# A change to a kernel

A Trainium2 kernel in raw Bass. Each change is traced through the code before it is run; then its result is given, and at the end why.

## The inputs

From the reference program:

~~~python
kernel_name = 'mk_prb_d2_jaxref_r8_9ec310'
~~~

The reference program's inputs, by name, type and shape:

~~~text
L0_attn_x: float32 [2, 1024, 128]
L0_attn_wq: float32 [128, 128]
L0_attn_wk: float32 [128, 128]
L0_attn_wv: float32 [128, 128]
L0_attn_wgq: float32 [128, 64]
L0_attn_wgk: float32 [128, 64]
L0_attn_wgv: float32 [128, 64]
L0_attn_r_out_w: float32 [64, 128]
L0_attn_gate_local_w: float32 [16, 8]
L0_attn_gate_remote_w: float32 [16, 8]
L0_attn_w_out: float32 [128, 128]
L0_ffn_wg: float32 [128, 8]
L0_ffn_w1: float32 [8, 128, 512]
L0_ffn_b1: float32 [8, 512]
L0_ffn_w2: float32 [8, 512, 128]
L0_ffn_b2: float32 [8, 128]
L1_attn_Wq: float32 [128, 128]
L1_attn_bq: float32 [128]
L1_attn_Wk: float32 [128, 128]
L1_attn_bk: float32 [128]
L1_attn_Wv: float32 [128, 128]
L1_attn_bv: float32 [128]
L1_attn_Wo: float32 [128, 128]
L1_attn_bo: float32 [128]
L1_ffn_Wgate: float32 [128, 8]
L1_ffn_bgate: float32 [8]
L1_ffn_W1: float32 [8, 128, 256]
L1_ffn_b1: float32 [8, 256]
L1_ffn_W2: float32 [8, 128, 256]
L1_ffn_b2: float32 [8, 256]
L1_ffn_Wg: float32 [8, 256, 256]
L1_ffn_bg: float32 [8, 256]
L1_ffn_Wl: float32 [8, 256, 256]
L1_ffn_bl: float32 [8, 256]
L1_ffn_W3: float32 [8, 256, 128]
L1_ffn_b3: float32 [8, 128]
~~~

## The kernel

This version passes the check below. Parts that the changes do not touch are left out, as marked.

~~~python
from contextlib import ExitStack
import numpy as np
import concourse.bass as bass
from concourse import mybir
F32 = mybir.dt.float32
BF16 = mybir.dt.bfloat16
I32 = mybir.dt.int32
U32 = mybir.dt.uint32
ALU = mybir.AluOpType
ACT = mybir.ActivationFunctionType
X = mybir.AxisListType.X
P = 128
B, S = 2, 1024
N = B * S
T = N // P
E = 8
WIN = 32
NLAT = 64
CH = 256
NCH = S // CH
NC = B * NCH
NB = CH // WIN
NP2 = NB // 2
UL, UG = NP2, CH // P
U = UL + UG
NU = NC * U
HD = 8
HG = 4
LH = 8
REPS = (8, 4, 2, 2)
NQ = N // 512
WARM = {"scores": 4, "values": 3, "last_chunk": 4, "norm": 15, "start": 8, "turn_x": 2, "turn_x1": 5, "routing": 20,
        "features": 5, "after_inverse": 4, "inverse_step": 4, "mix": 5}
NH = P // HD
VW = HD + 1
NEG = -1e30
F0 = 512
CAP = N // E
J0 = E * CAP // P
F1 = 256
J1 = 2 * N // P + E - 1
W12, WGL, W3 = 2 * F1, 4 * F1, 2 * P
BIAS1 = 4 * F1 + P
WS = W3
NBC = 4 * F1 // P
FFN0_AFTER = 3
NWE = 3
WEIGHTS = ["wq", "wk", "wv", "wout", "rout", "Wq", "Wk", "Wv", "Wo"]
COL = {name: 128 * i for i, name in enumerate(WEIGHTS)}
# ... lines 50 to 53 left out
NW = at
CF = {}
# ... lines 56 to 60 left out
NCF = at
CB = {}
# ... lines 63 to 66 left out
NCB = at
def constants():
# ... lines 69 to 82 left out
    f["trash0"] = N + P * np.arange(J0)[None] + p[:, None]
    f["trash1"] = 2 * N + P * np.arange(J1)[None] + p[:, None]
    f["reset"] = np.broadcast_to(np.arange(P) % T != 0, (P, P))
    f["thresholds"] = np.broadcast_to(P * np.arange(16), (P, 16))
    f["thresholds_one"] = np.ones((P, E))
    f["part"] = p[:, None]
    f["hi"] = np.broadcast_to(1 + np.arange(2 * T), (P, 2 * T))
    b = {"before": p[:, None] < p[None], "ones": np.ones((P, P)), "iota": np.broadcast_to(p, (P, P))}
    i = p[:, None] % WIN
    b["spread"] = p[:, None] == p[None] % WIN
    j = np.arange(64)[None]
    local = (j > i) & (j <= i + WIN)
    b["local"] = np.where(np.tile(local, (1, 8)), 0, NEG)
    b["first"] = np.where(np.tile(np.concatenate([local & (j >= WIN), local], 1), (1, 4)), 0, NEG)
    cf, cb = np.zeros((P, NCF), np.float32), np.zeros((P, NCB), mybir.dt.np(BF16))
    for src, dst, cols in ((f, cf, CF), (b, cb, CB)):
        for k, v in src.items():
            dst[:, cols[k]:cols[k] + v.shape[1]] = v
    return cf, cb
class Steps:
    def __init__(self, eng, sem):
        self.eng, self.sem, self.n, self.base = eng, sem, 0, 0
    def __call__(self, ins):
        self.mark(ins)
        self.wait()
    def mark(self, ins):
        ins.then_inc(self.sem, 1)
        self.n += 1
    def wait(self, back=0):
        self.eng.wait_ge(self.sem, self.base + (self.n - back))
def turns(eng, step, peel, trips, unroll, total):
    for i in range(peel):
        step(0, i, True)
    with eng.Fori(0, trips) as q:
        for k in range(peel, peel + unroll):
            step(q, k, False)
    for i in range(peel + trips * unroll, total):
        step(0, i, True)
def tile_turns(eng, step):
    turns(eng, step, 4, 8, 4, J1 + 4)
def expert_reader(eng, te):
    loaded = {}
    def expert_of(q, k):
        key = (id(q), k)
        if key not in loaded:
            loaded[key] = (q, eng.value_load(te[0:1, bass.ds(4 * q + k, 1)], min_val=0, max_val=E - 1))
        return loaded[key][1]
    return expert_of
def program(nc, ins, out):
    ctx = ExitStack()
    def sb(name, shape, dt=F32):
        return ctx.enter_context(nc.sbuf_tensor(name, shape, dt))
    def sem(name):
        return ctx.enter_context(nc.semaphore(name))
    def dram(name, rows):
        return nc.dram_tensor(name, [rows, P], F32, kind="Internal").ap()
    xn0_rows, xn1_rows = dram("xn0_rows", N), dram("xn1_rows", N)
    y0_rows = dram("y0_rows", N + J0 * P)
    y1_rows = dram("y1_rows", 2 * N + J1 * P)
    with ctx:
        wts, cf, cb = sb("wts", [P, NW]), sb("cf", [P, NCF]), sb("cb", [P, NCB], BF16)
        rows1 = sb("rows1", [P, 3 * P + E])
        x = sb("x", [P, T, P])
        xn = sb("xn", [P, T, P])
        xnT = sb("xnT", [P, B, WIN + S])
        stats, mv, var, sq, rstd = sb("stats", [P, T, 6]), sb("mv", [P, T, 2]), sb("var", [P, T]), sb("sq", [P, T]), sb("rstd", [P, T])
        shift_by = sb("shift_by", [P, T])
        gate_w = sb("gate_w", [P, 2, P])
        lg, oh, oh2 = sb("lg", [P, T, E]), sb("oh", [P, T, E]), sb("oh2", [P, T, E])
        ta, tb = sb("ta", [P, T, E]), sb("tb", [P, T, E])
# ... lines 153 to 158 left out
        slot, lo, hi = sb("slot", [P, 2, T]), sb("lo", [P, 2, T]), sb("hi", [P, 2, T])
        slot_i, lo_i, hi_i = sb("slot_i", [P, 2, T], I32), sb("lo_i", [P, 2, T], I32), sb("hi_i", [P, 2, T], I32)
        is_lo = sb("is_lo", [P, T, P], BF16)
        is_hi = sb("is_hi", [P, 2 * T, J1])
# ... lines 163 to 165 left out
        passed = sb("passed", [P, J1, E])
        te_f, te = sb("te_f", [P, J1]), sb("te", [P, J1], I32)
        inv, ra, rb = sb("inv", [P, 2, J1]), sb("ra", [P, J1]), sb("rb", [P, J1])
        rocc = sb("rocc", [P, J1])
        from0, to0 = sb("from0", [P, J0], I32), sb("to0", [P, J0], I32)
        from1, to1 = sb("from1", [P, J1], I32), sb("to1", [P, J1], I32)
        xw, sumT = sb("xw", [P, NB, 2 * WIN]), sb("sumT", [P, B, NLAT])
        qT, kT, gkgv = sb("qT", [P, 2, CH]), sb("kT", [P, WIN + CH]), sb("gkgv", [P, 80])
        rout1, sumR = sb("rout1", [P, P]), sb("sumR", [P, P])
        shared = sb("shared", [P, 15520])
        w1s = sb("w1s", [P, E, WS])
        off = [0]
        def part(*dims):
            n, at = int(np.prod(dims)), off[0]
            off[0] += n
            return shared[:, at:at + n]
        qd_flat, kd_flat, vd_flat = part(2, NB, HG, WIN), part(2, 4, WIN + CH), part(2, NP2, 4, P)
        qd = qd_flat.rearrange("p (r b h i) -> p r b h i", r=2, b=NB, h=HG)
        kd = kd_flat.rearrange("p (r u s) -> p r u s", r=2, u=4)
        vd = vd_flat.rearrange("p (r g c) -> p r g c", r=2, c=P)
        att_flat, attT_flat = part(NB, 4, HD), part(NB, WIN)
        shifted, probT = (part(2, 512).rearrange("p (r n) -> p r n", r=2) for _ in range(2))
        oall_flat = part(NB, 4, 33)
        oall = oall_flat.rearrange("p (g c) -> p g c", c=33)
        gqx = part(S)
        gkd_flat = part(LH, NLAT)
        gkd = gkd_flat.rearrange("p (h n) -> p h n", h=LH)
        gvd_flat = part(7, P)
        gvd = {8: gvd_flat[:, 0:P], 4: gvd_flat[:, P:3 * P], 2: gvd_flat[:, 3 * P:]}
        tg = part(2, 2, CH).rearrange("p (r a c) -> p r a c", r=2, a=2)
        rmax, rsum = sb("rmax", [P, 2, 8]), sb("rsum", [P, NB * 4])
        rrem, remn, remT = sb("rrem", [P, LH]), sb("remn", [P, P]), sb("remT", [P, P])
        near, mix = sb("near", [P, CH]), sb("mix", [P, CH])
        we = sb("we", [P, NWE, 2 * F0 + 4])
        b2e = sb("b2e", [P, NWE, P])
        rows0, xgT = sb("rows0", [P, J0, P]), sb("xgT", [P, 2 * P])
        xg, ysb = rows0[:, 0:4, :], rows0[:, 4:8, :]
        hT = sb("hT", [P, 4, 2 * P])
        kexp, kf = sb("kexp", [P, 4, P]), sb("kf", [P, 4, P])
        vf = sb("vf", [P, 4, P + 1])
        bk_parts, bk_high, bk_mid = (sb(n, [P, P], BF16) for n in ("bk_parts", "bk_high", "bk_mid"))
        kvx, ksum = sb("kvx", [P, B, P + NH]), sb("ksum", [P, B])
        qe, qf0, qf1, at1, aT = (sb(n, [P, 512]) for n in ("qe", "qf0", "qf1", "at1", "aT"))
        den, rden = sb("den", [P, 2, 2 * NH]), sb("rden", [P, 2, 2 * NH])
        xtT = sb("xtT", [P, 2, P])
        b3rows, brow, bcol = sb("b3rows", [P, E, P]), sb("brow", [E * NBC, P]), sb("bcol", [P, E * NBC])
        w12b = shared[:, 0:4 * W12].rearrange("p (r c) -> p r c", r=4)
        wglb = shared[:, 4 * W12:4 * W12 + 4 * WGL].rearrange("p (r c) -> p r c", r=4)
        h2b, zT2 = kexp[:].rearrange("p (r a) d -> p r a d", r=2), kf[:].rearrange("p (r a) d -> p r a d", r=2)
        zeros = qe
        sil2, oT2 = at1[:].rearrange("p (r a d) -> p r a d", r=2, a=2), aT[:].rearrange("p (r a d) -> p r a d", r=2, a=2)
        bank = [ctx.enter_context(nc.psum_tensor(f"bank{i}", [P, 512], F32)) for i in range(8)]
        q_bank, num_bank, qf = (bank[6], bank[5]), (bank[7], bank[0]), (qf0, qf1)
        hidden_bank = (2, 3, 4, 5)
        def w(name, width=P):
            return wts[:, COL[name]:COL[name] + width]
        def c(name, width):
            return cf[:, CF[name]:CF[name] + width]
        def cbf(name, width, start=0):
            return cb[:, CB[name] + start:CB[name] + start + width]
        ident = c("ident", P)
        s_x = [sem(f"x_in{i}") for i in range(4)]
        s_cf, s_cb, s_wts, s_rows1 = sem("f32_constants_in"), sem("bf16_constants_in"), sem("weights_in"), sem("rows1_in")
        s_w1, s_rstd, s_xn2 = sem("w1_in"), sem("rstd_ready"), sem("xn_ready_by_act")
        dve_own, pool_own = sem("dve_own"), sem("pool_own")
        s_zero, s_y0z, s_xn, s_xt, s_xTs, s_xnd = (sem(n) for n in (
            "buffers_filled", "y0_zeroed", "xn_ready", "x_turned", "xnT_ready", "xn_in_dram"))
        s_lg, s_gin, s_gexp, s_cnt, s_pos, s_posread, s_islo, s_inv, s_route = (sem(n) for n in (
            "logits", "gate_in", "gate_exp", "choices_ready", "positions", "positions_read", "is_lo_ready", "inverse",
            "routed"))
        s_gatew, s_rout1, s_const, s_preset = sem("gate_w_ready"), sem("rout1_in"), sem("latent_constants"), sem("buffers_preset")
        s_xw, s_sum, s_q, s_k, s_v, s_gates = (sem(n) for n in (
            "xw_ready", "sums_ready", "queries_made", "keys_made", "values_made", "gates_made"))
        s_qT, s_gq, s_kT, s_gkgv, s_vd, s_tg = (sem(n) for n in (
            "qT_ready", "gq_ready", "kT_ready", "gkgv_ready", "vd_ready", "tanh_ready"))
        s_qd, s_kd, s_gkd, s_gvd = (sem(n) for n in ("qd_ready", "kd_ready", "gkd_ready", "gvd_ready"))
        s_S, s_max, s_sub, s_tr, s_exp, s_pv, s_ol, s_or = (sem(n) for n in (
            "scores", "maxima", "shifted", "shifted_turned", "probT_ready", "weighted", "local_out", "remote_out"))
        s_att, s_attT, s_near, s_rrem, s_remt, s_remT, s_rem, s_mixr, s_mix, s_proj, s_x1 = (sem(n) for n in (
            "att_ready", "attT_ready", "near_ready", "remote_sums", "remote_turned", "remT_ready", "remote_made", "remote_gated", "mixed", "projected", "x_added"))
        s_lgread, s_invread = sem("logits_read"), sem("inverse_read")
        s_we = [sem(f"we_in{i}") for i in range(NWE)]
        s_rows0 = [sem(f"rows0_in{e}") for e in range(E)]
        s_xg = [sem(f"rows_in{i}") for i in range(4)]
        s_ys = [sem(f"rows_out{i}") for i in range(4)]
        s_tx, s_xgT, s_h, s_gelu, s_y, s_ysb = (sem(n) for n in (
            "rows_turned", "rowsT_ready", "hidden", "gelu_done", "y_made", "y_ready"))
        s_y0 = [sem(f"y0_back{i}") for i in range(4)]
        s_parts = sem("bk_parts_ready")
        s_stats, s_last_quarter = sem("statistics_ready"), sem("last_quarter_added")
        s_hit, s_ids = sem("slot_tile_hit"), sem("high_parts_ready")
        s_bo, s_kv, s_kexp, s_vf, s_kmin, s_kf, s_kvsum, s_kvx = (sem(n) for n in (
            "bo_added", "kv_made", "kexp_ready", "vf_ready", "kexp_clipped", "kf_ready", "kv_summed", "kvx_ready"))
        s_qp, s_qe, s_qf, s_num, s_at, s_aTt, s_aT, s_o1, s_x2 = (sem(n) for n in (
            "q1_made", "qe_ready", "qf_ready", "num_made", "at_ready", "at_turned", "aT_ready", "att1_made", "x2_added"))
        t_x, t_xTs, t_h, t_h2, t_z, t_g, t_gb, t_sil, t_o, t_oT, t_oTs, t_y, t_ysb = (
            sem("t_" + n) for n in ("x", "xTs", "h", "h2", "z", "g", "gb", "sil", "o", "oT", "oTs", "y", "ysb"))
        s_w12, s_wgl = [sem(f"w12_in{i}") for i in range(4)], [sem(f"wgl_in{i}") for i in range(4)]
        s_brow, s_b3, s_bT, s_bcol = sem("bias_rows_in"), sem("b3_in"), sem("biases_turned"), sem("bias_columns")
        s_te = sem("tile_experts")
        s_yk = [sem(f"y1_back{i}") for i in range(4)]
        s_second, s_res, s_out = sem("second_shares"), sem("result"), sem("out_done")
        block = ctx.enter_context(nc.Block())
        def gv_parts(n):
            return sum(LH // REPS[i % NCH] for i in range(n))
        def ids_of(layer):
            n, width = ((T, J0), (2 * T, J1))[layer]
            return ids[:].rearrange("p n a j -> p (n a j)")[:, 0:n * 2 * width].rearrange("p (n a j) -> p n a j", n=n, a=2)
        def x_tile_T(t):
            b, o = divmod(t * P, S)
            return xnT[:, b, WIN + o:WIN + o + P]
        @block.sync
        def _(sp):
            xv = ins["x"].rearrange("(t p) d -> p t d", p=P)
            for i in range(4):
                sp.dma_start(x[:, 4 * i:4 * i + 4, :], xv[:, 4 * i:4 * i + 4, :]).then_inc(s_x[i], 16)
            sp.dma_start(cf[:], ins["cf"]).then_inc(s_cf, 16)
            sp.dma_start(cb[:], ins["cb"]).then_inc(s_cb, 16)
            sp.dma_start(wts[:], ins["wts"]).then_inc(s_wts, 16)
            rout = ins["wts"][:, COL["rout"]:COL["rout"] + P]
# ... lines 286 to 306 left out
            for k in range(4):
                sp.wait_ge(s_ys[k], 16 * (J0 // 4))
            yd = y0_rows[0:N, :].rearrange("(t p) d -> p t d", p=P)
            for i in range(4):
                sp.dma_start(xn[:, 4 * i:4 * i + 4, :], yd[:, 4 * i:4 * i + 4, :]).then_inc(s_y0[i], 16)
            xd = xn1_rows.rearrange("(t p) d -> p t d", p=P)
            for i in range(4):
                sp.wait_ge(s_xn, 4 + i + 1)
# ... lines 315 to 317 left out
            expert_of = expert_reader(sp, te)
            def stream(q, k, single):
                i = 4 * q + k
                if single and k >= J1:
                    return
                e = expert_of(q, k)
                if not single or k >= 4:
                    sp.wait_ge(t_h, i - 3)
                sp.dma_start(w12b[:, k % 4, :], ins["w1s"].rearrange("p e c -> p (e c)")[:, bass.ds(e * (W12 + WGL + W3), W12)]).then_inc(s_w12[k % 4], 16)
                if not single or k >= 4:
                    sp.wait_ge(t_g, i - 3)
                sp.dma_start(wglb[:, k % 4, :], ins["w1s"].rearrange("p e c -> p (e c)")[:, bass.ds(e * (W12 + WGL + W3) + W12, WGL)]).then_inc(s_wgl[k % 4], 16)
            tile_turns(sp, stream)
            for k in range(4):
                sp.wait_ge(s_ys[k], 16 * (J0 // 4 + (J1 - k + 3) // 4))
            yd = y1_rows[0:2 * N, :].rearrange("(k t p) d -> k p t d", k=2, p=P)
            for i in range(4):
                b, o = divmod(512 * i, S)
# ... lines 336 to 346 left out
        def _(pool):
# ... lines 348 to 372 left out
            def windows(n):
                b, start = n // NCH, n % NCH * CH
                if n:
                    pool.wait_ge(s_v, n)
                for half in range(2):
                    src = xnT[:, b, start + WIN * half:start + WIN * half + CH]
                    pool.tensor_copy(xw[:, :, WIN * half:WIN * half + WIN], src.rearrange("p (b i) -> p b i", i=WIN)).then_inc(s_xw, 1)
            def split_heads(n):
                r = n % 2
                pool.wait_ge(s_qT, n + 1)
                if n >= 2:
                    pool.wait_ge(s_S, U * (n - 2) + UL)
                for hh in range(HG):
                    pool.tensor_scalar(qd[:, r, :, hh, :], qT[:, r, :].rearrange("p (b i) -> p b i", i=WIN), c("mine", 4)[:, hh:hh + 1], None,
                                       ALU.mult).then_inc(s_qd, 1)
                pool.wait_ge(s_kT, n + 1)
                for u in range(4):
                    pool.tensor_scalar(kd[:, r, u, :], kT[:], c("mine_u", 4)[:, u:u + 1], None, ALU.mult).then_inc(s_kd, 1)
            def latent_keys(n):
                at = n % NCH * 16
                pool.wait_ge(s_gkgv, n + 1)
                pool.tensor_tensor(gkd[0:64, :, at:at + 16], gkgv[0:64, 0:16].unsqueeze(1).broadcast_to([64, LH, 16]),
                                   c("gk_head", LH)[0:64].unsqueeze(2).broadcast_to([64, LH, 16]), ALU.mult).then_inc(s_gkd, 1)
            def latent_values(n):
                reps = REPS[n % NCH]
                if n:
                    pool.wait_ge(s_pv, U * n)
                for g in range(LH // reps):
                    o = gvd[reps][:, P * g:P * g + 9 * reps].rearrange("p (r o) -> p r o", o=9)[:, :, 0:HD]
                    v_ = gkgv[:, 16 + HD * reps * g:16 + HD * reps * (g + 1)].rearrange("p (r d) -> p r d", d=HD)
                    pool.tensor_tensor(o, v_, c(f"rep{reps}", reps).unsqueeze(2).broadcast_to([P, reps, HD]), ALU.mult).then_inc(s_gvd, 1)
            def rows_of(j):
                pool.indirect_dma_start(
                    out=rows0[:, j, :], out_offset=None, in_=xn0_rows,
                    in_offset=bass.IndirectOffsetOnAxis(ap=from0[:, j:j + 1].bitcast(U32), axis=0)
                ).then_inc(s_rows0[j // 2], 16)
            def rows_back(j):
                pool.wait_ge(s_ysb, j + 1)
                pool.indirect_dma_start(
                    out=y0_rows, in_=rows0[:, j, :], in_offset=None,
                    out_offset=bass.IndirectOffsetOnAxis(ap=to0[:, j:j + 1].bitcast(U32), axis=0)
                ).then_inc(s_ys[j % 4], 16)
            windows(0)
            split_heads(0)
# ... lines 417 to 444 left out
                    pool.memset(o, 0.0).then_inc(s_parts, 1)
                elif b_ is None:
                    pool.tensor_copy(o, a).then_inc(s_parts, 1)
                else:
                    pool.tensor_tensor(o, a, b_, ALU.subtract).then_inc(s_parts, 1)
            for n, (row, src) in enumerate(((0, bk_high), (32, bk_mid), (64, left2))):
                pool.wait_ge(s_parts, 5 + n)
                pool.tensor_copy(bk_parts[row:row + 1, :], src[row:row + 1, :]).then_inc(s_parts, 1)
            pool.wait_ge(s_parts, 8)
            def gather(i):
                pool.indirect_dma_start(
                    out=xg[:, i % 4, :], out_offset=None, in_=xn1_rows,
                    in_offset=bass.IndirectOffsetOnAxis(ap=from1[:, i:i + 1].bitcast(U32), axis=0)
                ).then_inc(s_xg[i % 4], 16)
            def scatter(i):
                pool.indirect_dma_start(
                    out=y1_rows, in_=ysb[:, i % 4, :], in_offset=None,
                    out_offset=bass.IndirectOffsetOnAxis(ap=to1[:, i:i + 1].bitcast(U32), axis=0)
                ).then_inc(s_ys[i % 4], 16)
            pool.wait_ge(s_rows1, 16)
            pool.wait_ge(s_xn, 8)
            pool.wait_ge(s_xn2, 8)
            pool.tensor_tensor(x[:], x[:], rows1[:, 2 * P:3 * P].unsqueeze(1).broadcast_to([P, T, P]), ALU.add).then_inc(s_bo, 1)
            pool.wait_ge(s_hit, 1)
            shape = [P, 2 * T, J1]
            pool.tensor_tensor(ids_of(1)[:, :, 0, :], is_hi[:], c("hi", 2 * T).unsqueeze(2).broadcast_to(shape), ALU.mult).then_inc(s_ids, 1)
            pool.wait_ge(s_route, 2)
            pool.wait_ge(s_xnd, 128)
            for i in range(3):
                gather(i)
            for i in range(J1 + 3):
                if i + 3 < J1:
                    if i:
                        pool.wait_ge(t_x, i)
                    gather(i + 3)
                if i >= 3:
                    pool.wait_ge(t_ysb, i - 2)
                    scatter(i - 3)
            pool.wait_ge(s_yk[1], 32)
            b, o = divmod(512, S)
            first = xnT[:, b, o:o + 512].rearrange("p (t d) -> p t d", d=P)
            tiles_ = slice(4, 8)
            pool.tensor_tensor(first, first, w1c[:, tiles_].unsqueeze(2).broadcast_to([P, 4, P]), ALU.mult).then_inc(s_last_quarter, 1)
            pool.wait_ge(s_last_quarter, 1)
            pool.tensor_tensor(x[:, tiles_, :], x[:, tiles_, :], first, ALU.add).then_inc(s_last_quarter, 1)
            pool.wait_ge(s_last_quarter, 2)
            pool.wait_ge(s_second, 2)
            pool.tensor_tensor(x[:, tiles_, :], x[:, tiles_, :], xn[:, tiles_, :], ALU.add).then_inc(s_last_quarter, 1)
        @block.scalar
        def _(act):
            def normalise(layer):
                act.wait_ge(s_rstd, layer + 1)
                for t in range(T):
                    if t % 4 >= 2:
                        last = act.activation(xn[:, t, :], x[:, t, :], ACT.Identity, bias=shift_by[:, t:t + 1], scale=rstd[:, t:t + 1])
                    if t % 4 == 3:
                        last.then_inc(s_xn2, 1)
            def evacuate_xT(layer):
                for i in range(4):
                    b, o = divmod(512 * i, S)
                    act.wait_ge(s_xt, 4 * layer + i + 1)
                    act.copy(xnT[:, b, WIN + o:WIN + o + 512], bank[i % 2][:]).then_inc(s_xTs, 1)
            def gate_exp(layer, n, src):
                act.wait_ge(s_gin, layer + 1)
                act.activation(n, src, ACT.Exp).then_inc(s_gexp, 1)
            normalise(0)
            evacuate_xT(0)
            act.wait_ge(s_cf, 16)
            def queries(n):
                act.wait_ge(s_q, n + 1)
                if n >= 2:
                    act.wait_ge(s_gates, n - 1)
                act.copy(qT[:, n % 2, :], bank[6][:, 0:CH]).then_inc(s_qT, 1)
                at = n % NCH * CH
                act.copy(gqx[0:64, at:at + CH], bank[6][0:64, CH:2 * CH]).then_inc(s_gq, 1)
            def keys(n):
                if n:
                    act.wait_ge(s_kd, 4 * n)
                act.copy(kT[:], bank[7][:, 0:WIN + CH]).then_inc(s_kT, 1)
            def latents(n):
                if n:
                    act.wait_ge(s_gvd, gv_parts(n))
                act.copy(gkgv[:], bank[7][:, WIN + CH:WIN + CH + 80]).then_inc(s_gkgv, 1)
            def values(n):
                act.wait_ge(s_v, n + 1)
                if n == 0:
                    act.wait_ge(s_preset, 2)
                if n >= 2:
                    act.wait_ge(s_pv, U * (n - 2) + UL)
                for blk in range(2):
                    rows = slice(64 * blk, 64 * blk + 64)
                    act.copy(vd[rows, n % 2, :, 33 * blk:33 * blk + 32], bank[6][rows, :].rearrange("p (g c) -> p g c", c=32)).then_inc(s_vd, 1)
            def gates(n):
                act.wait_ge(s_gates, n + 1)
                if n >= 2:
                    act.wait_ge(s_mix, n - 1)
                act.activation(tg[:, n % 2], bank[7][:].rearrange("p (a c) -> p a c", a=2), ACT.Tanh, scale=0.5).then_inc(s_tg, 1)
            def exponent(g):
                n, u = divmod(g, U)
                act.wait_ge(s_tr, g + 1)
                if g >= 2:
                    act.wait_ge(s_pv, g - 1)
                wide = 512 if u < UL else LH * P // REPS[n % NCH]
                act.activation(probT[:, g % 2, 0:wide], bank[2 + g % 2][:, 0:wide], ACT.Exp).then_inc(s_exp, 1)
            def weighted(n, u):
                g = U * n + u
                act.wait_ge(s_pv, g + 1)
                if n and u == 0:
                    act.wait_ge(s_att, n)
                act.copy(oall_flat.rearrange("p (r b u c) -> p r u b c", r=NP2, b=2, u=4)[:, u],
                         bank[4 + g % 2][:].rearrange("p (u x) -> p u x", u=4)[:, :, 0:66].rearrange("p u (b c) -> p u b c", b=2)).then_inc(s_ol, 1)
            def remote(n):
                act.wait_ge(s_remt, n + 1)
                if n:
                    act.wait_ge(s_rem, n)
                act.copy(remT[:], bank[6][:, 0:P]).then_inc(s_remT, 1)
            def experts():
                act.wait_ge(s_tx, 1)
                act.copy(xgT[:], bank[0][:, 0:2 * P]).then_inc(s_xgT, 1)
                for e in range(E):
                    for f in range(4):
                        act.wait_ge(s_h, 4 * e + f + 1)
                        act.activation(hT[:, f, :], bank[hidden_bank[f]][:, 0:2 * P], ACT.Gelu_apprx_tanh,
                                       bias=we[:, e % NWE, 2 * F0 + f:2 * F0 + f + 1]).then_inc(s_gelu, 1)
                    if e + 1 < E:
                        act.wait_ge(s_tx, e + 2)
                        act.copy(xgT[:], bank[0][:, 0:2 * P]).then_inc(s_xgT, 1)
# ... lines 572 to 607 left out
            def keys_values(g):
                act.wait_ge(s_kv, g + 1)
                if g >= 2:
                    act.wait_ge(s_kvsum, 2 * g - 2)
                kv = bank[g % 2][:].rearrange("p (t c) -> p t c", t=2)
                four = slice(2 * (g % 2), 2 * (g % 2) + 2)
                act.activation(kexp[:, four, :], kv[:, :, 0:P], ACT.Exp).then_inc(s_kexp, 1)
                act.copy(vf[:, four, 0:P], kv[:, :, P:2 * P]).then_inc(s_vf, 1)
# ... lines 616 to 637 left out
            act.wait_ge(s_bcol, 1)
            act.wait_ge(t_x, 1)
            act.copy(xtT[:, 0, :], bank[6][:, 0:P]).then_inc(t_xTs, 1)
            act.wait_ge(s_route, 2)
            expert_of = expert_reader(act, te)
            def bias(e, k):
                return bcol[:, bass.ds(e * NBC + k, 1)]
            def tile(q, k, single):
                i = 4 * q + k
                if not single or k < J1:
                    e = expert_of(q, k)
                    act.wait_ge(t_h, i + 1)
                    if not single or k >= 2:
                        act.wait_ge(t_z, i - 1)
                    for a in range(2):
                        last = act.activation(h2b[:, k % 2, a, :], bank[(0, 2)[k % 2]][:, F1 + P * a:F1 + P * a + P], ACT.Identity, bias=bias(e, 2 + a))
                    last.then_inc(t_h2, 1)
                if not single or k + 1 < J1:
                    act.wait_ge(t_x, i + 2)
                    if not single or k:
                        act.wait_ge(t_h, i)
                    act.copy(xtT[:, (k + 1) % 2, :], bank[6][:, 0:P]).then_inc(t_xTs, 1)
                if not single or 1 <= k <= J1:
                    e = expert_of(q, k - 1)
                    act.wait_ge(t_g, i)
                    if not single or k >= 3:
                        act.wait_ge(t_o, i - 2)
                    for a in range(2):
                        last = act.activation(sil2[:, (k - 1) % 2, a, :], bank[(1, 3)[(k - 1) % 2]][:, P * a:P * a + P], ACT.Silu, bias=bias(e, 4 + a))
                    last.then_inc(t_sil, 1)
            tile_turns(act, tile)
            for i in range(4):
                act.wait_ge(s_yk[i], 32)
# ... lines 671 to 674 left out
        def _(pe):
            pe.wait_ge(s_cf, 16)
            logits_bank, prefix_bank, inverse_bank = (bank[5], bank[4]), (bank[7], bank[5]), (bank[7], bank[4])
            def keep_warm(b, n):
                for _ in range(n):
                    pe.matmul(bank[b][:], cbf("ones", P), cbf("before", 4 * P), start=True, stop=True)
            def logits(layer, name, tiles):
                for t in tiles:
                    pe.wait_ge(s_xTs, 4 * layer + t // 4 + 1)
                    mm = pe.matmul(logits_bank[layer][:, E * t:E * t + E], x_tile_T(t), w(name, E), start=True, stop=True)
                if t == T - 1:
                    mm.then_inc(s_lg, 1)
# ... lines 687 to 702 left out
            def prefix(layer):
                pe.wait_ge(s_cnt, layer + 1)
                pe.matmul(prefix_bank[layer][:, 0:P], cbf("before", P), chosen_bf[:].rearrange("p e t -> p (e t)"), start=True, stop=False)
                pe.matmul(prefix_bank[layer][:, 0:P], cbf("ones", P), earlier_bf[:].rearrange("p e t -> p (e t)"), start=False, stop=True)
                pe.matmul(prefix_bank[layer][:, P:P + E], cbf("ones", P), total_bf[:], start=True, stop=True).then_inc(s_pos, 1)
            def inverse(layer, n, width, done):
                if layer == 1:
                    pe.wait_ge(s_ids, 1)
                for i in range(n):
                    if layer == 1 and i % WARM["inverse_step"] == 0:
                        keep_warm(2, 1)
                    pe.wait_ge(s_islo, done + i + 1)
                    pe.matmul(inverse_bank[layer][:, 0:2 * width], is_lo[:, i % T, :], ids_of(layer)[:, i, :, :],
                              start=(i == 0), stop=(i == n - 1)).then_inc(s_inv, 1)
# ... lines 717 to 723 left out
            def tokens(n, start, width):
                at = n % NCH * CH + start
                return xnT[:, n // NCH, at:at + width]
            def queries(n):
                if n:
                    pe.wait_ge(s_vd, 2 * n)
                if n == FFN0_AFTER + 2:
                    pe.wait_ge(s_ysb, J0)
                pe.matmul(M0[:, 0:CH], w("wq"), tokens(n, WIN, CH), start=True, stop=True)
                pe.matmul(M0[:, CH:2 * CH], w("wgq"), tokens(n, WIN, CH), start=True, stop=True).then_inc(s_q, 1)
            def keys(n):
                return pe.matmul(M1[:, 0:WIN + CH], w("wk"), tokens(n, 0, WIN + CH), start=True, stop=True)
            def latents(n):
                pe.wait_ge(s_sum, n + 1)
                b, c_ = n // NCH, n % NCH
                at = WIN + CH
                pe.matmul(M1[:, at:at + 16], w("wgk"), sumT[:, b, 16 * c_:16 * c_ + 16], start=True, stop=True)
                return pe.matmul(M1[:, at + 16:at + 80], sumR[:], w("wgv", 64), start=True, stop=True)
            def values(n):
                pe.wait_ge(s_xw, 2 * n + 2)
                for pr in range(NP2):
                    mm = pe.matmul(M0[:, P * pr:P * pr + P], xw[:, 2 * pr:2 * pr + 2, :].rearrange("p b i -> p (b i)"), w("wv"),
                                   start=True, stop=True)
                mm.then_inc(s_v, 1)
            def gates(n):
                pe.wait_ge(s_kT, min(n + 2, NC))
                pe.wait_ge(s_gkgv, n + 1)
                pe.wait_ge(s_qT, n + 1)
                for a in range(2):
                    mm = pe.matmul(M1[:, CH * a:CH * a + CH], gate_w[:, a, :], qT[:, n % 2, :], start=True, stop=True)
                mm.then_inc(s_gates, 1)
            def scores(g):
# ... lines 756 to 759 left out
                if u < UL:
# ... lines 761 to 763 left out
                    mask = "first" if u == 0 and n % NCH == 0 else "local"
                    pe.matmul(to[:], cbf("spread", P), cbf(mask, 512), start=True, stop=False, skip_group_check=True)
                    for blk in range(2):
                        at = WIN * (2 * u + blk)
                        mm = pe.matmul(to[:].rearrange("p (u b j) -> p u b j", u=4, b=2)[:, :, blk, :],
                                       qd[:, r, 2 * u + blk].rearrange("p h i -> p (h i)"), kd[:, r, :, at:at + 2 * WIN],
                                       start=False, stop=(blk == 1), skip_group_check=True)
                else:
                    if u == UL:
# ... lines 773 to 776 left out
                    at, nl = n % NCH * CH + P * (u - UL), P // REPS[n % NCH]
                    mm = pe.matmul(to[:, 0:LH * nl].rearrange("p (h n) -> p h n", h=LH), gqx[:, at:at + P], gkd[:, :, 0:nl], start=True, stop=True)
                mm.then_inc(s_S, 1)
            def groups(g):
                n, u = divmod(g, U)
                return 4 if u < UL else LH // REPS[n % NCH]
            def turn(g):
                pe.wait_ge(s_sub, g + 1)
                if g >= 2:
                    pe.wait_ge(s_exp, g - 1)
                for i in range(groups(g)):
                    mm = pe.transpose(bank[2 + g % 2][:, P * i:P * i + P], shifted[:, g % 2, P * i:P * i + P], ident)
                mm.then_inc(s_tr, 1)
# ... lines 790 to 804 left out
            def turn_remote(n):
                pe.wait_ge(s_or, UG * n + UG)
                pe.wait_ge(s_gq, min(n + 3, NC))
                pe.transpose(M0[:, 0:P], remn[:], ident).then_inc(s_remt, 1)
            def remote(n):
                pe.wait_ge(s_tg, min(n + 2, NC))
                pe.wait_ge(s_remT, n + 1)
                if n == 0:
                    pe.wait_ge(s_rout1, 32)
                for t in range(2):
                    mm = pe.matmul(M1[:, P * t:P * t + P], (w("rout"), rout1[:])[t], remT[:], start=True, stop=True)
                mm.then_inc(s_rem, 1)
            def project(n):
                pe.wait_ge(s_mix, n + 1)
                for t in range(2):
                    mm = pe.matmul(M1[:, P * t:P * t + P], mix[:, P * t:P * t + P], w("wout"), start=True, stop=True)
                mm.then_inc(s_proj, 1)
            def turn_rows(e):
                pe.wait_ge(s_rows0[e], 32)
                for s in range(2):
                    mm = pe.transpose(bank[0][:, P * s:P * s + P], rows0[:, 2 * e + s, :], ident)
                mm.then_inc(s_tx, 1)
            def experts():
# ... lines 828 to 831 left out
                for e in range(E):
                    pe.wait_ge(s_we[e % NWE], 32 * (e // NWE + 1))
                    pe.wait_ge(s_xgT, e + 1)
                    for f in range(4):
                        if e == 0 and f < 2:
                            pe.wait_ge(s_exp, g - 1 + f)
                        if e == 0 and f >= 2:
                            pe.wait_ge(s_or, UG * FFN0_AFTER + f - 1)
                        pe.matmul(bank[hidden_bank[f]][:, 0:2 * P], we[:, e % NWE, P * f:P * f + P], xgT[:], start=True, stop=True).then_inc(s_h, 1)
                    if e + 1 < E:
                        turn_rows(e + 1)
# ... lines 843 to 938 left out
            def keys_values(g):
                if g >= 2:
                    pe.wait_ge(s_kf, g - 1)
                    pe.wait_ge(s_vf, g - 1)
                pe.matmul(bank[g % 2][:].rearrange("p (t c) -> p t c", t=2)[:, :, 0:P], cbf("ones", P),
                          bk_parts[:].unsqueeze(1).broadcast_to([P, 2, P]), start=True, stop=False, skip_group_check=True)
                for t in range(2):
                    mm = pe.matmul(bank[g % 2][:, 2 * P * t:2 * P * t + 2 * P], x_tile_T(2 * g + t), w("Wk", 2 * P),
                                   start=False, stop=(t == 1), skip_group_check=True)
                mm.then_inc(s_kv, 1)
            def sum_kv(g):
                pe.wait_ge(s_kf, g + 1)
                for t in range(2 * g, 2 * g + 2):
                    pe.matmul(bank[2 + g // 4][:, 0:P + 1], kf[:, t % 4, :], vf[:, t % 4, :],
                              start=(t % 8 == 0), stop=(t % 8 == 7)).then_inc(s_kvsum, 1)
# ... lines 954 to 962 left out
            def queries(i):
                b, o = divmod(512 * i, S)
                pe.matmul(q_bank[i % 2][:], w("Wq"), xnT[:, b, WIN + o:WIN + o + 512], start=True, stop=True).then_inc(s_qp, 1)
            queries(0)
            keep_warm(4, WARM["features"])
            sum_kv(T // 2 - 1)
            for i in range(NQ + 3):
# ... lines 970 to 999 left out
                if i == NQ + 2:
                    pe.wait_ge(s_xg[0], 16)
                    pe.wait_ge(s_brow, 16 * E)
                    pe.transpose(bank[2][:, 0:E * NBC], brow[:], c("ident", E * NBC)[0:E * NBC, :]).then_inc(s_bT, 1)
                    pe.transpose(bank[6][:, 0:P], xg[:, 0, :], ident).then_inc(t_x, 1)
                if i >= 3:
                    m = i - 3
# ... lines 1007 to 1013 left out
            def weights(e, start, width):
                return w1s[:].rearrange("p e c -> p (e c)")[:, bass.ds(e * WS + start, width)]
            expert_of = expert_reader(pe, te)
            def tile(q, k, single):
                i = 4 * q + k
                if not single or k < J1:
                    expert_of(q, k)
                    pe.wait_ge(t_xTs, i + 1)
                    pe.wait_ge(s_w12[k % 4], 16 * (q + (k // 4 + 1)))
                    if not single or k >= 2:
                        pe.wait_ge(t_z, i - 1)
                    for f in range(4):
                        mm = pe.matmul(bank[(0, 2)[k % 2]][:, P * f:P * f + P], w12b[:, k % 4, P * f:P * f + P], xtT[:, k % 2, :], start=True, stop=True)
                    mm.then_inc(t_h, 1)
                if not single or k + 1 < J1:
                    pe.wait_ge(s_xg[(k + 1) % 4], 16 * (q + (k + 1) // 4 + 1))
                    pe.transpose(bank[6][:, 0:P], xg[:, (k + 1) % 4, :], ident).then_inc(t_x, 1)
                if not single or 1 <= k <= J1:
                    pe.wait_ge(t_z, i)
                    pe.wait_ge(s_wgl[(k - 1) % 4], 16 * (q + ((k - 1) // 4 + 1)))
                    if not single or k >= 3:
                        pe.wait_ge(t_o, i - 2)
                    for f in range(4):
                        for a in range(2):
                            mm = pe.matmul(bank[(1, 3)[(k - 1) % 2]][:, P * f:P * f + P], wglb[:, (k - 1) % 4, 2 * F1 * a + P * f:2 * F1 * a + P * f + P],
                                           zT2[:, (k - 1) % 2, a, :], start=(a == 0), stop=(a == 1))
                    mm.then_inc(t_g, 1)
                if not single or 2 <= k <= J1 + 1:
                    e = expert_of(q, k - 2)
                    pe.wait_ge(t_o, i - 1)
                    if not single or k >= 3:
                        pe.wait_ge(t_ysb, i - 2)
                    for a in range(2):
                        mm = pe.matmul(bank[5][:, 0:P], oT2[:, (k - 2) % 2, a, :], weights(e, P * a, P), start=(a == 0), stop=(a == 1))
                    mm.then_inc(t_y, 1)
            tile_turns(pe, tile)
        @block.vector
        def _(dve):
            own = Steps(dve, dve_own)
            def tt(o, a, b_, op):
                own(dve.tensor_tensor(o, a, b_, op))
            def ts(o, a, s1, op1, s2=None, op2=None):
                own(dve.tensor_scalar(o, a, s1, s2, op1, *(() if op2 is None else (op2,))))
            def stt(o, a, s, b_, op1, op2):
                own(dve.scalar_tensor_tensor(o, a, s, b_, op1, op2))
            def reduce(o, a, op):
                own(dve.tensor_reduce(o, a, X, op))
            def over_e(ap):
                return ap.unsqueeze(2).broadcast_to([P, T, E])
            def over_t(ap):
                return ap.unsqueeze(1).broadcast_to([P, T, E])
            def norm(layer):
# ... lines 1066 to 1090 left out
            def best(m, ident_, one_hot):
                reduce(m, lg[:], ALU.max)
                tt(ta[:], lg[:], over_e(m), ALU.is_lt)
                stt(ta[:], ta[:], float(E), over_t(c("iota_e", E)), ALU.mult, ALU.add)
                reduce(ident_, ta[:], ALU.min)
                tt(one_hot, over_t(c("iota_e", E)), over_e(ident_), ALU.is_equal)
            def count(layer, choices):
                own(dve.tensor_copy(chosen[:].rearrange("p e t -> p t e"), choices))
                own(dve.tensor_tensor_scan(upto[:].rearrange("p e t -> p (e t)"), c("reset", P),
                                           chosen[:].rearrange("p e t -> p (e t)"), 0.0, ALU.mult, ALU.add))
                own.mark(dve.tensor_copy(chosen_bf[:], chosen[:]))
                own.mark(dve.tensor_copy(total_bf[:], upto[:, :, T - 1]))
                own.mark(dve.tensor_tensor(earlier_bf[:], upto[:], chosen[:], ALU.subtract))
                own.wait()
                dve.sem_inc(s_cnt, 1)
            def positions(layer):
                dve.wait_ge(s_pos, layer + 1)
                own(dve.tensor_copy(pos[:].rearrange("p e t -> p (e t)"), (bank[7], bank[5])[layer][:, 0:P]))
                dve.sem_inc(s_posread, 1)
            def own_position(one_hot, o):
                tt(ta[:], one_hot, pos[:].rearrange("p e t -> p t e"), ALU.mult)
                reduce(o, ta[:], ALU.add)
# ... lines 1113 to 1131 left out
            def one_hot_slots(done, n, first=0):
                lo_n = lo[:].rearrange("p k t -> p (k t)")
                for i in range(first, n):
                    if i >= T:
                        dve.wait_ge(s_inv, done + i - T + 1)
                    dve.tensor_scalar(is_lo[:, i % T, :], cbf("iota", P), lo_n[:, i:i + 1], None, ALU.is_equal).then_inc(s_islo, 1)
# ... lines 1138 to 1158 left out
            def choose_expert():
                dve.wait_ge(s_lg, 1)
                dve.tensor_copy(lg[:].rearrange("p t e -> p (t e)"), bank[5][:, 0:T * E]).then_inc(s_lgread, 1)
                dve.wait_ge(s_lgread, 1)
                best(m1[:], id1[:], oh[:])
                tt(ta[:], lg[:], over_e(m1[:]), ALU.subtract)
                dve.sem_inc(s_gin, 1)
                count(0, oh[:])
            def place():
                dve.wait_ge(s_gexp, 1)
                reduce(esum[:], tb[:], ALU.add)
                own(dve.reciprocal(gate[:], esum[:]))
                own_position(oh[:], own_pos[:])
                ts(keep[:], own_pos[:], float(CAP), ALU.is_lt)
                tt(gate[:], gate[:], keep[:], ALU.mult)
                stt(slot[:, 0, :], id1[:], float(CAP), own_pos[:], ALU.mult, ALU.add)
                ts(keep[:], keep[:], float(-2 * N), ALU.mult, float(2 * N), ALU.add)
                tt(slot[:, 0, :], slot[:, 0, :], keep[:], ALU.add)
            dve.wait_ge(s_zero, 7)
            att = att_flat.rearrange("p (g d) -> p g d", d=HD)
            def sums(n):
                b, at = n // NCH, n % NCH
                src = xnT[:, b, WIN + CH * at:WIN + CH * at + CH].rearrange("p (n k) -> p n k", k=S // NLAT)
                own(dve.tensor_reduce(sumT[:, b, 16 * at:16 * at + 16], src, X, ALU.add))
                reps = REPS[at]
                if n:
                    dve.wait_ge(s_k, n + 1)
                dve.tensor_copy(sumR[:].rearrange("p (r n) -> p r n", r=reps),
                                sumT[:, b, 0:P // reps].unsqueeze(1).broadcast_to([P, reps, P // reps])).then_inc(s_sum, 1)
            def shift(g):
                n, u = divmod(g, U)
                parts, each = (8, 64) if u < UL else (LH, P // REPS[n % NCH])
                s3 = bank[g % 2][:, 0:parts * each].rearrange("p (b j) -> p b j", j=each)
                dve.wait_ge(s_S, g + 1)
                dve.tensor_reduce(rmax[:, g % 2, :], s3, X, ALU.max).then_inc(s_max, 1)
                dve.wait_ge(s_max, g + 1)
                if g >= 2:
                    dve.wait_ge(s_tr, g - 1)
                dve.tensor_tensor(shifted[:, g % 2, 0:parts * each].rearrange("p (b j) -> p b j", j=each), s3,
                                  rmax[:, g % 2, :].unsqueeze(2).broadcast_to([P, parts, each]), ALU.subtract).then_inc(s_sub, 1)
            def local_out(n):
                dve.wait_ge(s_ol, UL * n + UL)
                own(dve.reciprocal(rsum[:], oall[:, :, 32]))
                for hh in range(HG):
                    rows = slice(32 * hh, 32 * hh + 32)
                    last = dve.tensor_tensor(att[rows], oall[rows, :, HD * hh:HD * hh + HD], rsum[rows].unsqueeze(2).broadcast_to([32, NB * 4, HD]), ALU.mult)
                last.then_inc(s_att, 1)
                dve.wait_ge(s_att, n + 1)
                dve.transpose(attT_flat, att_flat).then_inc(s_attT, 1)
# ... lines 1208 to 1231 left out
            def near_part(n):
                dve.wait_ge(s_attT, n + 1)
                dve.wait_ge(s_tg, n + 1)
                dve.scalar_tensor_tensor(near[:], tg[:, n % 2, 0, :], 1.0, attT_flat, ALU.add, ALU.mult).then_inc(s_near, 1)
            def mixed(n):
                dve.wait_ge(s_rem, n + 1)
                dve.scalar_tensor_tensor(mix[:], tg[:, n % 2, 1, :], 1.0, bank[7][:, 0:CH], ALU.add, ALU.mult).then_inc(s_mixr, 1)
                dve.wait_ge(s_mixr, n + 1)
                dve.wait_ge(s_near, n + 1)
                dve.tensor_tensor(mix[:], mix[:], near[:], ALU.add).then_inc(s_mix, 1)
            def onto_stream(n):
                dve.wait_ge(s_proj, n + 1)
                xs = x[:, 2 * n:2 * n + 2, :]
                dve.tensor_tensor(xs, xs, bank[7][:, 0:CH].rearrange("p (t d) -> p t d", d=P), ALU.add).then_inc(s_x1, 1)
            def experts():
                for j in range(J0):
                    e, s = divmod(j, 2)
                    dve.wait_ge(s_y, j + 1)
                    dve.tensor_tensor(rows0[:, j, :], bank[6 + s][:, 0:P], b2e[:, e % NWE, :], ALU.add).then_inc(s_ysb, 1)
            def add_rows(i):
                dve.wait_ge(s_x1, NC - 2 + i // 2 - 1)
                dve.wait_ge(s_y0[i], 16)
                for t in range(4 * i, 4 * i + 4):
                    own.mark(dve.scalar_tensor_tensor(x[:, t, :], xn[:, t, :], gate[:, t:t + 1], x[:, t, :], ALU.mult, ALU.add))
                own.wait()
# ... lines 1257 to 1316 left out
            def keys(g):
                four = slice(2 * (g % 2), 2 * (g % 2) + 2)
                dve.wait_ge(s_kexp, g + 1)
                dve.tensor_scalar(kexp[:, four, :], kexp[:, four, :], 1.0, None, ALU.min).then_inc(s_kmin, 1)
                dve.wait_ge(s_kmin, g + 1)
                dve.wait_ge(s_vf, g + 1)
                kv = bank[g % 2][:].rearrange("p (t c) -> p t c", t=2)
                dve.scalar_tensor_tensor(kf[:, four, :], kv[:, :, 0:P], 0.0, kexp[:, four, :], ALU.max, ALU.add).then_inc(s_kf, 1)
# ... lines 1325 to 1399 left out
            def bias(e, k):
                return bcol[:, bass.ds(e * NBC + k, 1)]
            def tile(q, k, single):
                i = 4 * q + k
                if not single or k < J1:
                    e = expert_of(q, k)
                    dve.wait_ge(t_h2, i + 1)
                    if not single or k >= 2:
                        dve.wait_ge(t_g, i - 1)
                    for a in range(2):
                        last = dve.scalar_tensor_tensor(zT2[:, k % 2, a, :], bank[(0, 2)[k % 2]][:, P * a:P * a + P], bias(e, a), h2b[:, k % 2, a, :], ALU.add, ALU.mult)
                    last.then_inc(t_z, 1)
                if not single or 1 <= k <= J1:
                    e = expert_of(q, k - 1)
                    dve.wait_ge(t_sil, i)
                    if not single or k >= 3:
                        dve.wait_ge(t_y, i - 2)
                    for a in range(2):
                        last = dve.scalar_tensor_tensor(oT2[:, (k - 1) % 2, a, :], bank[(1, 3)[(k - 1) % 2]][:, F1 + P * a:F1 + P * a + P], bias(e, 6 + a),
                                                        sil2[:, (k - 1) % 2, a, :], ALU.add, ALU.mult)
                    last.then_inc(t_o, 1)
                if not single or 2 <= k <= J1 + 1:
                    e = expert_of(q, k - 2)
                    dve.wait_ge(t_y, i - 1)
                    dve.wait_ge(s_ys[(k - 2) % 4], 16 * (q + (J0 // 4 + (k - 2) // 4)))
                    dve.tensor_tensor(ysb[:, (k - 2) % 4, :], bank[5][:, 0:P], b3rows[:].rearrange("p e d -> p (e d)")[:, bass.ds(e * P, P)], ALU.add).then_inc(t_ysb, 1)
            tile_turns(dve, tile)
            for i in (0, 2, 3):
# ... lines 1428 to 1437 left out
def kernel(**inputs):
# ... lines 1439 to 1452 left out
    def chunks(m, n):
        return m.reshape(E, n, P, -1).transpose(0, 2, 1, 3).reshape(E, P, -1)
# ... lines 1455 to 1464 left out
    ins = {k: nc.dram_tensor(f"in_{k}", v.shape, mybir.dt.from_np(v.dtype), kind="ExternalInput").ap() for k, v in arrays.items()}
    out = nc.dram_tensor("out", (N, P), F32, kind="ExternalOutput").ap()
# ... lines 1467 to 1470 left out
~~~

## The check

Each version is built for the chip and then run in the instruction-level simulator with its race detector on. The run must end, and the outputs must be finite and agree with the reference within bounds. A version can fail by a data race, a semaphore race, a deadlock, NaN or inf, wrong values, a read of memory that it has not written, or a refusal by the build. The simulator fills memory that was never written with NaN and refuses most reads of bytes that still belong to an earlier tile. The race detector takes semaphore waits and drains, with what follows from them, as order. Queue order serves between TensorE's matmuls and transposes, except in the row-tile case below; on another engine it does not order a compute instruction's write after an earlier compute instruction's read, whatever the distance. It also counts as data races, when nothing orders them, two engines on one PSUM bank and 32-partition quadrant, reads included; two matmuls from different row tiles of one tiling mode into one bank and quadrant; and two Pool instructions in which different Q7 cores both read or both write the same 16 partitions, the cores being counted from each operand's start partition. A wait on an engine's compute instruction covers its earlier compute instructions. Most reads of SBUF or PSUM bytes last written under another tensor's name are refused, padding included.

## Change 1, to the kernel above

~~~diff
--- before.py
+++ after.py
@@ -199,6 +199,7 @@
         we = sb("we", [P, NWE, 2 * F0 + 4])
         b2e = sb("b2e", [P, NWE, P])
         rows0, xgT = sb("rows0", [P, J0, P]), sb("xgT", [P, 2 * P])
+        ig, isc = sb("ig", [P, 1], I32), sb("isc", [P, 1], I32)
         xg, ysb = rows0[:, 0:4, :], rows0[:, 4:8, :]
         hT = sb("hT", [P, 4, 2 * P])
         kexp, kf = sb("kexp", [P, 4, P]), sb("kf", [P, 4, P])
@@ -252,6 +253,7 @@
             "rows_turned", "rowsT_ready", "hidden", "gelu_done", "y_made", "y_ready"))
         s_y0 = [sem(f"y0_back{i}") for i in range(4)]
         s_parts = sem("bk_parts_ready")
+        s_index = sem("index_ready")
         s_stats, s_last_quarter = sem("statistics_ready"), sem("last_quarter_added")
         s_hit, s_ids = sem("slot_tile_hit"), sem("high_parts_ready")
         s_bo, s_kv, s_kexp, s_vf, s_kmin, s_kf, s_kvsum, s_kvx = (sem(n) for n in (
@@ -472,14 +474,33 @@
             pool.wait_ge(s_xnd, 128)
             for i in range(3):
                 gather(i)
-            for i in range(J1 + 3):
-                if i + 3 < J1:
-                    if i:
-                        pool.wait_ge(t_x, i)
-                    gather(i + 3)
-                if i >= 3:
-                    pool.wait_ge(t_ysb, i - 2)
-                    scatter(i - 3)
+            def tile(q, k, single):
+                i = 4 * q + k
+                if single:
+                    if k + 3 < J1:
+                        if k:
+                            pool.wait_ge(t_x, k)
+                        gather(k + 3)
+                    if 3 <= k < J1 + 3:
+                        pool.wait_ge(t_ysb, k - 2)
+                        scatter(k - 3)
+                    return
+                turn = 2 * (k - 4)
+                pool.wait_ge(t_x, i)
+                pool.tensor_copy(ig[:], from1[:, bass.ds(i + 3, 1)]).then_inc(s_index, 1)
+                pool.wait_ge(s_index, 8 * q + turn + 1)
+                pool.indirect_dma_start(
+                    out=xg[:, (k + 3) % 4, :], out_offset=None, in_=xn1_rows,
+                    in_offset=bass.IndirectOffsetOnAxis(ap=ig[:].bitcast(U32), axis=0)
+                ).then_inc(s_xg[(k + 3) % 4], 16)
+                pool.wait_ge(t_ysb, i - 2)
+                pool.tensor_copy(isc[:], to1[:, bass.ds(i - 3, 1)]).then_inc(s_index, 1)
+                pool.wait_ge(s_index, 8 * q + turn + 2)
+                pool.indirect_dma_start(
+                    out=y1_rows, in_=ysb[:, (k - 3) % 4, :], in_offset=None,
+                    out_offset=bass.IndirectOffsetOnAxis(ap=isc[:].bitcast(U32), axis=0)
+                ).then_inc(s_ys[(k - 3) % 4], 16)
+            tile_turns(pool, tile)
             pool.wait_ge(s_yk[1], 32)
             b, o = divmod(512, S)
             first = xnT[:, b, o:o + 512].rearrange("p (t d) -> p t d", d=P)
~~~

### Trace

1. Hunks in order.
 - Hunk 1 adds SBUF tensors `ig` and `isc`, each [P, 1] I32.
 - Hunk 2 adds semaphore `s_index`.
 - Hunk 3 replaces Pool's unrolled gather/scatter loop by `tile`, run through `tile_turns`. It touches `from1`, `to1`, `ig`, `isc`, `xg`, `ysb`, `xn1_rows`, `y1_rows`, `t_x`, `t_ysb`, `s_xg`, `s_ys` and `s_index`.

2. Space: the two tensors hold 4 bytes per partition each. The total cannot be formed because declarations are left out, and the growth is tiny. One more semaphore is likewise a small growth.

3. Trip counts. N = 2048, so J1 = 4096/128 + 7 = 39. `turns(eng, step, 4, 8, 4, J1 + 4)` gives singles k = 0..3, loop i = 4q+k with q = 0..7 and k = 4..7 (i = 4..35), then singles 36..42.
 - Gathers: 0, 1, 2 ahead of the loop; singles 0..3 gather 3..6; loop turns gather 7..38. Single 36 has 39 < 39 false. All 39 gathers appear once.
 - Scatters: single 3 does 0; the loop does 1..32; singles 36..41 do 33..38; single 42 fails `k < J1 + 3` (42). All 39 appear once.
 The old loop ran i = 0..41, so the added turn 42 issues nothing.

4. Slots in the loop. Gather i+3 belongs in slot (i+3)%4, and since 4q vanishes modulo 4, `(k + 3) % 4` is the same. At q=0, k=4 this is gather 7, slot 3; at q=7, k=7 it is gather 38, slot 2, and 38%4 = 2. Scatter i-3 uses `(k - 3) % 4`: i=4 gives scatter 1, slot 1; i=35 gives scatter 32, slot 0. The semaphore indices match these slots.

5. Dynamic columns. `from1[:, bass.ds(i + 3, 1)]` runs over columns 7..38 of 39, and `to1[:, bass.ds(i - 3, 1)]` over 1..32. Both stay inside [P, J1]. The copies are I32 to I32 in SBUF on GpSimd, which the Trainium skill's GPSIMD page lists among its memory operations. Indices are at most 2N + 39·128 - 1 = 9087, so even a conversion through fp32 would be exact. A register start in an operand is a form PE, ACT and DVE already take with `bcol`, `w1s` and `b3rows`. Pool's own use of it has no unseen buffer behind it.

6. Do `from1` and `to1` hold data by then? `pool.wait_ge(s_route, 2)` stands before the first gather, as before. The writers of layer 1's routing are partly left out, but the same wait covered the old direct read by the DMA. The reader now includes a Pool compute instruction, on the queue that made that wait.

7. `s_index` values. Each loop turn increments twice, at k=4 with `turn` 0, at k=7 with `turn` 6. For q=0, k=4 the waits are 1 and 2; q=0, k=7: 7 and 8; q=1, k=4: 9 and 10; q=7, k=7: 63 and 64. Increments per trip are 8, so the base 8q is exact. Every wait follows its own increment on the same queue, and no later increment is issued until that wait passes. A wait can therefore be met by one increment only. The singles neither increment nor wait.

8. Read after write on the index. Does the gather read `ig` before the copy lands, given that Pool's cores are not synchronised by queue order? `pool.wait_ge(s_index, 8 * q + turn + 1)` sits between copy and DMA, and the increment is attached to the copy itself. `isc` has the same shape with +2. Closed on both.

9. Write after read on the index, the serious question. `ig` is one column, rewritten each turn. Turn i: copy `ig`, gather i+3, copy `isc`, wait, scatter i-3. Turn i+1 then overwrites `ig`. No wait on `s_xg` of gather i+3 comes first: `pool.wait_ge(t_x, i)` at turn i+1 needs i+1 transposes, tiles 0..i, and PE has waited only for gathers through i. So gather i+3's data movement may still be in flight when `ig` changes. With i=4: gather 7 takes index column 7, and turn 5 requires only `t_x` 5 before writing column 8 into `ig`.

10. Who reads the offsets? The DMA is issued from Pool. The Trainium skill's DMA page says a SWDGE's descriptors are computed by GpSimd's Q7 cores and hold addresses; the SDMA engines then consume descriptors. On that account the index column is consumed during Pool's own instruction, not by the later data movement. Between gather i+3 and the next write of `ig` stands `pool.wait_ge(s_index, 8 * q + turn + 2)`, on the `isc` copy issued after the gather. A wait on an engine's compute instruction covers its earlier compute instructions, so the gather's index read has ended before `ig` is rewritten.

11. The same for `isc`: scatter i-3 reads it at the end of turn i. Turn i+1 copies `ig` and waits for that copy (+1 of the next turn) before copying `isc` again. At the trip boundary, q=0, k=7 ends with 8; q=1, k=4 waits for 9 before its `isc` copy. So the alternation supplies an ordering wait for both buffers. If a checker instead charges the offset read to the DMA's completion, neither wait would cover it and this would be a data race. That residue cannot be settled from the lines.

12. Slot reuse of data. Gather i+3 overwrites the slot of tile i-1; `t_x` at least i means tiles 0..i-1 are transposed. Correct. Scatter i-3 needs `ysb` of tile i-3: `t_ysb` at least i-2. Correct. DVE's reuse waits on `s_ys` unchanged, and the waits in singles use the same numbers as the old loop.

13. Liveness. Does a stalled `isc` copy hold back a gather PE needs? At turn i the gather goes out before the `t_ysb` wait, in the old order. The index waits depend only on Pool's copies. Turn 4 needs `t_ysb` 2, tile 1, whose operands gathers 0..7 cover. No cycle appears.

14. Weighing. Counts, slots, bounds and RAW order hold. The riskiest access is the rewrite of `ig` under an unfinished gather, closed by the second `s_index` wait if the offset read belongs to Pool's instruction. The forecast is a pass, with a data race on `ig`/`isc` as the main alternative.

Verdict before the run: it passes the check (chance of passing: 62 in 100).

### Result

The version failed with a data race.

~~~text
RaceCondition: Single-core race (core 0)
WRITE(ig) without proper synchronization with prior op READ(ig) that updates rows_in3 to 32, but this WRITE only waited on rows_in3 >= 16.
Prior Instruction I-797 :  PL DMACopy out=[dt.float32@rows0_set+384:[[2048, 128], [1, 128]]] in=[dt.float32@xn1_rows_set:[[128, 2048], [1, 128]], dt.uint32@ig_set:[[1, 128], [1, 1]], R[Pool_last_index_795]] queue=qPoolDynamic mode=Copy oob_is_err=True cce_op=AluOpType.bypass single_packet=False ant_dge_precooked=False  update:S[rows_in3]+=16
Current Instruction I-817 :  PL TensorCopy out=[dt.int32@ig_set:[[1, 128], [1, 1]]] in=[dt.int32@from1_set:R[Pool_tmp_822][[39, 128], [1, 1]]]  update:S[index_ready]++1
~~~

## Trying a fix

The message charges the offset read to gather completion. Gather 7 (q=0, k=4) reads `ig` and takes `rows_in3` from 16 to 32. At turn 5 the copy rewrites `ig` after `pool.wait_ge(t_x, 5)`, which covers tiles 0 to 4 and hence only gather 3's 16. Step 9 raised this order; step 10 closed it wrongly, because the `s_index` wait covers Pool's copies, not the DMA. The single column `ig` set it off, and `isc` has the same slip with scatters. A repair must keep each column until its DMA completes. Four columns, indexed like the data slots, suffice: a reuse four turns later follows `t_x` at least i+4 or `t_ysb` at least i+2, which imply the old gather or scatter completed. No added wait is needed.

~~~diff
--- before.py
+++ after.py
@@ -200,5 +200,5 @@
         b2e = sb("b2e", [P, NWE, P])
         rows0, xgT = sb("rows0", [P, J0, P]), sb("xgT", [P, 2 * P])
-        ig, isc = sb("ig", [P, 1], I32), sb("isc", [P, 1], I32)
+        ig, isc = sb("ig", [P, 4], I32), sb("isc", [P, 4], I32)
         xg, ysb = rows0[:, 0:4, :], rows0[:, 4:8, :]
         hT = sb("hT", [P, 4, 2 * P])
@@ -487,17 +487,18 @@
                     return
                 turn = 2 * (k - 4)
+                gcol, scol = (k + 3) % 4, (k - 3) % 4
                 pool.wait_ge(t_x, i)
-                pool.tensor_copy(ig[:], from1[:, bass.ds(i + 3, 1)]).then_inc(s_index, 1)
+                pool.tensor_copy(ig[:, gcol:gcol + 1], from1[:, bass.ds(i + 3, 1)]).then_inc(s_index, 1)
                 pool.wait_ge(s_index, 8 * q + turn + 1)
                 pool.indirect_dma_start(
                     out=xg[:, (k + 3) % 4, :], out_offset=None, in_=xn1_rows,
-                    in_offset=bass.IndirectOffsetOnAxis(ap=ig[:].bitcast(U32), axis=0)
+                    in_offset=bass.IndirectOffsetOnAxis(ap=ig[:, gcol:gcol + 1].bitcast(U32), axis=0)
                 ).then_inc(s_xg[(k + 3) % 4], 16)
                 pool.wait_ge(t_ysb, i - 2)
-                pool.tensor_copy(isc[:], to1[:, bass.ds(i - 3, 1)]).then_inc(s_index, 1)
+                pool.tensor_copy(isc[:, scol:scol + 1], to1[:, bass.ds(i - 3, 1)]).then_inc(s_index, 1)
                 pool.wait_ge(s_index, 8 * q + turn + 2)
                 pool.indirect_dma_start(
                     out=y1_rows, in_=ysb[:, (k - 3) % 4, :], in_offset=None,
-                    out_offset=bass.IndirectOffsetOnAxis(ap=isc[:].bitcast(U32), axis=0)
+                    out_offset=bass.IndirectOffsetOnAxis(ap=isc[:, scol:scol + 1].bitcast(U32), axis=0)
                 ).then_inc(s_ys[(k - 3) % 4], 16)
             tile_turns(pool, tile)
~~~

Gather 11 rewrites column 3 after `t_x` 8; tile 7's transpose waited for `rows_in3` 32. Scatter 5 rewrites column 1 after `t_ysb` 6; DVE's tile 5 waited for scatter 1 through `s_ys[1]`. The `s_index` counts do not change. Space grows by 24 bytes per partition before padding, against an unseen total. A later fault hidden by the early stop remains possible, but the data slots already rely on the same orders, so a pass is likely. Chance of passing: 88 in 100.

The patched version passed the check.

The run confirms that four columns each for `ig` and `isc` clear the race; the patched version was not run on a chip. The patch cures the fault: a column is rewritten only once `t_x` or `t_ysb` implies that its earlier DMA ended. It adds no wait, keeps the rolled loop and gives up 24 bytes per partition before padding. The `isc` half was not tested alone. The printed lines show no third place to mend.

## Why change 1 failed

The deciding rule comes from the message: an indirect DMA's offset column is one of its inputs, and that read ends only with the DMA's own completion. Before the change, `gather` and `scatter` read their offsets directly from columns of `from1` and `to1` that this loop does not rewrite.

Chip harm is unclear. The Trainium skill's DMA page has Q7 cores compute the descriptors, which suggests an early read.

The trace in hindsight. Step 10 went wrong, and step 11 followed it. Step 9 had the pair exactly, and step 10 then closed it with `pool.wait_ge(s_index, 8 * q + turn + 2)`, assuming that the offset read ends with Pool's instruction. The gather's own completion is `.then_inc(s_xg[(k + 3) % 4], 16)`, a different semaphore, and tracing `t_x` back to PE's `s_xg` wait, as step 9 did, shows that no wait before the next `ig` copy reached it.

Step 11 names `isc` too. There `t_ysb` 3 at turn 5 says nothing of scatter 1's end, so a second race of the same kind is likely there; no run reported it, and the patched version gives `isc` four columns as well. Step 11 also stated the alternative correctly but left it as residue. The counts in steps 3, 4 and 7 hold.

To carry over. When a loop copies an index into a reused SBUF column for an indirect DMA, check that the next copy into that column waits, directly or through another engine, for that DMA's completion. A wait on a later Pool compute instruction did not serve here.
